# A change to a kernel

A Trainium2 kernel in raw Bass. Each change is traced through the code before it is run; then its result is given, and at the end why.

## The inputs

From the reference program:

~~~python
kernel_name = 'mk_conv_preact_d2_conv_nchw512_r2_31fa46'
~~~

The reference program's inputs, by name, type and shape:

~~~text
x: float32 [8, 256, 32, 32]
L0_conv_w_sta: float32 [128, 256, 1, 1]
L0_conv_b_sta: float32 [128]
L0_conv_w_cv1: float32 [256, 512, 1, 1]
L0_conv_b_cv1: float32 [256]
L0_conv_w_cv2: float32 [256, 512, 1, 1]
L0_conv_b_cv2: float32 [256]
L0_conv_w_cvend: float32 [256, 512, 1, 1]
L0_conv_b_cvend: float32 [256]
L0_conv_w_dwh: float32 [512, 1, 1, 3]
L0_conv_b_dwh: float32 [512]
L0_conv_w_dwv: float32 [512, 1, 3, 1]
L0_conv_b_dwv: float32 [512]
L0_conv_w_ddwh: float32 [512, 1, 1, 3]
L0_conv_b_ddwh: float32 [512]
L0_conv_w_ddwv: float32 [512, 1, 3, 1]
L0_conv_b_ddwv: float32 [512]
L0_conv_w_c1: float32 [512, 512, 1, 1]
L0_conv_b_c1: float32 [512]
L1_conv_w1: float32 [256, 256]
L1_conv_w2: float32 [256, 256]
~~~

## The kernel

This version passes the check below. Parts that the changes do not touch are left out, as marked.

~~~python
import math
import concourse.bass as bass
from concourse import mybir
from contextlib import ExitStack
F32 = mybir.dt.float32
F32R = mybir.dt.float32r
ALU = mybir.AluOpType
ACT = mybir.ActivationFunctionType
AX = mybir.AxisListType.X
P = 128
B = 8
C = 256
CT = C // P
H = W = 32
N = H * W
HALF = 512
C4 = 512
KT = C4 // P
LEVELS = 3
WP = W + 4
GROUP = C // 32
T_POOL = 0.9
EPS = 1e-6
K2 = 25
LOWEST = -3.4028235e38
# ... lines 26 to 33 stand in the diff
        self.sem, self.per, self.credit = sem, per, credit
    def at(self, image, k):
        return image * self.per + k + self.credit
class Steps:
    def __init__(self, eng, counted, image, k=0):
        self.eng, self.counted, self.image, self.k = eng, counted, image, k
    def did(self, ins):
        self.k += 1
        ins.then_inc(self.counted.sem, 1)
    def wait(self):
        self.eng.wait_ge(self.counted.sem, self.counted.at(self.image, self.k))
MIX = 8
def wait(eng, sig, image, k):
    eng.wait_ge(sig.sem, sig.at(image, k))
def image2d(ap):
    return ap.rearrange("p (h w) -> p h w", w=W)
class Chain:
    def __init__(self, ctx, nc):
        def sb(name, shape):
            return ctx.enter_context(nc.sbuf_tensor(name, shape, F32))
        def counted(name, per):
            return Signal(ctx.enter_context(nc.semaphore("chain_" + name)), per)
        self.nc = nc
        self.wide = sb("wide", [P, LEVELS + 1, N])
# ... lines 58 to 60 left out
        self.work_b = sb("work_b", [P, N])
        self.loaded = counted("loaded", 16)
        self.zeroed = counted("zeroed", LEVELS)
        self.done = counted("done", MIX * LEVELS)
        self.summed = counted("summed", 6 * LEVELS)
        self.turned = counted("turned", LEVELS)
# ... lines 67 to 72 stand in the diff
    def borrow(self, ctx):
        def sb(name, shape):
            return ctx.enter_context(self.nc.sbuf_tensor(name, shape, F32))
        self.zero = sb("zero", [P, H, WP])
        self.tall_sum = sb("tall_sum", [P, H + 4, W])
        self.sum_a = sb("sum_a", [P, (H + 2) * W])
        self.sum_b = sb("sum_b", [P, H, W])
    def inner(self, k):
        return image2d(self.wide[:, k])
# ... lines 82 to 87 left out
    def zero_first(self, act):
        wait(act, self.loaded, 0, 16)
        self.zero_level(0)
    def zero_next(self, act, level):
        wait(act, self.done, 0, MIX * level)
        act.sem_inc(self.gate, 1)
        self.zero_level(level)
    def zero_level(self, level):
        self.nc.scalar.copy(self.zero[:, :, 2:2 + W], self.inner(level)).then_inc(self.zeroed.sem, 1)
    def turned_hi(self, act, i, level, slot, hi):
        wait(act, self.turned, i, level + 1)
        self.nc.scalar.copy(hi, slot).then_inc(self.hi_done.sem, 1)
    def turned_lo(self, dve, i, level, slot, hi, lo):
        wait(dve, self.hi_done, i, level + 1)
        self.nc.vector.tensor_tensor(lo, slot, hi.bitcast(F32), ALU.subtract).then_inc(self.lo_done.sem, 1)
# ... lines 103 to 125 left out
    def maxima(self, dve, i, level, *steps):
        src, pairs, tall = self.inner(level), self.pairs, self.tall
        m4, four = image2d(self.work_b[:, :]), image2d(self.work_a[:, 0:N])
        mv = self.work_a[:, :].rearrange("p (h w) -> p h w", w=W)
        for step in steps or range(MIX - 1):
            own = Steps(dve, self.done, i, MIX * level + step)
            if step == 0:
                wait(dve, self.loaded, i, 16)
# ... lines 134 to 148 left out
    def column_maxima(self, dve, i, level):
        self.maxima(dve, i, level, *range(4, MIX - 1))
    def larger(self, own, out, in0, in1, first=False):
        if not first:
            own.wait()
        own.did(self.nc.vector.tensor_tensor(out, in0, in1, ALU.max))
    def mixture(self, dve, i, level, sums):
        own = Steps(dve, self.done, i, MIX * level + MIX - 1)
        own.wait()
# ... lines 158 to 163 stand in the diff
    def mixture_of_boxes(self, dve, i, level, slot):
        wait(dve, self.boxed, i, level + 1)
        self.mixture(dve, i + 1, level, image2d(slot))
class Pooled:
    ORDER = (0, 2, 1, 3)
# ... lines 169 to 175 stand in the diff
        self.stored = [ctx.enter_context(nc.semaphore(f"stored{n}")) for n in range(B)]
        self.hi_done = Signal(ctx.enter_context(nc.semaphore("pooled_hi")), KT)
        self.lo_done = Signal(ctx.enter_context(nc.semaphore("pooled_lo")), KT)
        self.levels = levels.rearrange("(l b) p n -> b p l n", b=B)
    def load_second(self, sp, i):
        sp.dma_start(self.second[:, :], self.levels[i, :, 2]).then_inc(self.second_in.sem, 16)
    def load_others(self, sp, i):
        sp.dma_start(self.shared[:, 2:4].bitcast(F32), self.levels[i, :, 1:LEVELS + 1:2]).then_inc(self.others_in.sem, 16)
    def hi(self, k):
        return {0: self.other[:, 2], 1: self.shared[:, 0], 2: self.other[:, 0], 3: self.shared[:, 1]}[k]
    def lo(self, k):
        return {0: self.other[:, 3], 1: self.shared[:, 2], 2: self.other[:, 1], 3: self.shared[:, 3]}[k]
    def raw(self, k):
        if k == 0:
            return self.chain.inner(0)
        return image2d(self.second[:, :] if k == 2 else self.lo(k).bitcast(F32))
    def split_hi(self, act, i, n):
        k = self.ORDER[n]
        wait(act, {0: self.chain.loaded, 2: self.second_in}.get(k, self.others_in), i, 16)
        self.nc.scalar.copy(image2d(self.hi(k)), self.raw(k)).then_inc(self.hi_done.sem, 1)
    def split_lo(self, dve, i, n):
        k = self.ORDER[n]
        wait(dve, self.hi_done, i, n + 1)
        self.nc.vector.tensor_tensor(image2d(self.lo(k)), self.raw(k), image2d(self.hi(k)).bitcast(F32),
                                     ALU.subtract).then_inc(self.lo_done.sem, 1)
def phase_a(nc, x, w, consts, keep, levels, x_all, rmc, box, chain, pooled):
    with ExitStack() as ctx:
        def sb(name, shape, dt=F32):
            return ctx.enter_context(nc.sbuf_tensor(name, shape, dt))
        def sem(name):
            return ctx.enter_context(nc.semaphore(name))
        xn = sb("xn", [P, 2, CT, N])
        w_sta = sb("w_sta", [P, CT, P])
        box_raw = sb("box_raw", [P, 8 * W])
        raw = {}
        for k, (first, end, lo, hi) in STAGED.items():
            raw[k] = x_all[:, first:end, 1, lo:hi]
        def flat(tile, k):
            return tile[:, :, :].rearrange("p (n t) o -> p n (t o)", n=STAGED[k][1] - STAGED[k][0])
        stats = sb("stats", [P, B, CT, 2, 6])
        mv = sb("mv", [P, B * CT, 2])
        dev = sb("dev", [P, B * CT])
        spread = sb("spread", [P, B * CT])
        rstd = sb("rstd", [P, B * CT])
        shift = sb("shift", [P, B * CT])
        ps = ctx.enter_context(nc.psum_tensor("ps_a", [P, 2, N], F32))
# ... lines 222 to 228 stand in the diff
        mean_done = sem("a_mean_done")
        dev_done = sem("a_dev_done")
        var_done = sem("a_var_done")
        eps_done = sem("a_eps_done")
        rstd_done = sem("a_rstd_done")
        shift_done = sem("a_shift_done")
        scaled_done = sem("a_scaled_done")
# ... lines 236 to 241 left out
        stored = pooled.stored
        block = ctx.enter_context(nc.Block())
        x_v = x.rearrange("b (t p) h w -> b p t (h w)", p=P)
        group = B // 2
        def of_group(g):
            return slice(g * group * CT, (g + 1) * group * CT)
        def rows(k):
            return w[k].rearrange("(t p) o -> p t o", p=P)
        @block.sync
        def _(sp):
# ... lines 252 to 269 stand in the diff
                     (keep["columns"][:, :], w["columns"]), (keep["ident"][:, :], consts["ident"])]
            for dst, src in loads:
                act.dma_start(dst, src).then_inc(sta_in, 16)
            nc.scalar.preload_act_table_set(SILU)
            act.wait_ge(sta_in, 16 * len(loads))
# ... lines 275 to 278 left out
            def split(k):
                act.wait_ge(weights_in[k], 16 * (STAGED[k][1] - STAGED[k][0]))
                nc.scalar.copy(flat(keep[k + "_hi"], k), raw[k]).then_inc(split_done, 1)
            for n in range(3):
                silu(n)
# ... lines 284 to 292 stand in the diff
            split("cvend")
            silu(5)
            split("c1")
# ... lines 296 to 301 stand in the diff
        @block.tensor
        def _(pe):
            def statistics(g):
                pe.wait_ge(mv_done, (g + 1) * group * CT)
                nc.tensor.matmul(ps_mean[:, of_group(g)], keep["group"][:, :], mv[:, of_group(g), 0],
                                 start=True, stop=True).then_inc(mean_done, 1)
                pe.wait_ge(dev_done, 3 * (g + 1))
                nc.tensor.matmul(ps_var[:, of_group(g)], keep["group"][:, :], spread[:, of_group(g)],
                                 start=True, stop=True).then_inc(var_done, 1)
            def convolve(n, u):
                pe.wait_ge(xn_done, CT * n + CT)
                pe.wait_ge(stem_done, n + 1)
                for h in range(2):
                    for k in range(CT):
                        last = nc.tensor.matmul(ps[:, u, h * HALF:(h + 1) * HALF], w_sta[:, k, :],
                                                xn[:, u, k, h * HALF:(h + 1) * HALF], start=(k == 0), stop=(k == CT - 1))
                last.then_inc(sta_done, 1)
# ... lines 319 to 321 left out
            for n in range(group - 1):
                convolve(n, n % 2)
            statistics(1)
            convolve(group - 1, (group - 1) % 2)
            with pe.Fori(group // 2, B // 2) as pair:
# ... lines 327 to 329 left out
        def _(pool):
# ... lines 331 to 337 left out
            def low_parts(names):
                for k in names:
                    pool.wait_ge(split_done, list(SPLIT).index(k) + 1)
                    nc.gpsimd.tensor_tensor(flat(keep[k + "_lo"], k), raw[k], flat(keep[k + "_hi"], k).bitcast(F32),
                                            ALU.subtract).then_inc(low_done, 1)
            inverse_deviations(0)
# ... lines 344 to 350 stand in the diff
                dve.wait_ge(x_in[i], 16)
                for t in range(CT):
                    for h in range(2):
                        nc.vector.bn_stats(stats[:, i, t, h, :], x_all[:, i, t, h * HALF:(h + 1) * HALF]).then_inc(stats_done, 1)
            def deviations(g):
                part = of_group(g)
                dve.wait_ge(stats_done, (g + 1) * group * CT * 2)
                for i in range(g * group, (g + 1) * group):
# ... lines 359 to 361 left out
                dve.wait_ge(mv_done, (g + 1) * group * CT)
                nc.vector.tensor_tensor(dev[:, part], mv[:, part, 0], ps_mean[:, part], ALU.subtract).then_inc(dev_done, 1)
                dve.wait_ge(dev_done, 3 * g + 1)
                nc.vector.tensor_tensor(dev[:, part], dev[:, part], dev[:, part], ALU.mult).then_inc(dev_done, 1)
                dve.wait_ge(dev_done, 3 * g + 2)
                nc.vector.tensor_tensor(spread[:, part], dev[:, part], mv[:, part, 1], ALU.add).then_inc(dev_done, 1)
                dve.wait_ge(var_done, g + 1)
                nc.vector.tensor_scalar(spread[:, part], ps_var[:, part], 1e-5, None, ALU.add).then_inc(eps_done, 1)
            def shifts(g):
                part = of_group(g)
                dve.wait_ge(rstd_done, g + 2)
                nc.vector.scalar_tensor_tensor(shift[:, part], ps_mean[:, part], -1.0, rstd[:, part], ALU.mult, ALU.mult).then_inc(shift_done, 1)
                dve.wait_ge(shift_done, g + 1)
            def normalise(n):
                u = n % 2
                dve.wait_ge(sta_done, n + 1)
                for t in range(CT):
                    at = n * CT + t
                    nc.vector.tensor_scalar(xn[:, u, t], x_all[:, n, t], rstd[:, at:at + 1], shift[:, at:at + 1],
# ... lines 381 to 385 left out
            for i in range(group):
                take_stats(i)
            deviations(0)
            take_stats(group)
# ... lines 390 to 392 left out
            for i in range(group + 1, B):
                take_stats(i)
                if i - group + 1 < group:
# ... lines 396 to 402 left out
            between = ((2, 3), (4,), (5, 6))
# ... lines 404 to 411 left out
def box_sum(nc, pe, box, out, hi, lo, lo_ready):
    rows, bank = P // W, HALF // W
    started = set()
    for part in (hi, lo):
        if part is lo:
            pe.wait_ge(*lo_ready)
        for k in range(N // P):
            first, end = max(rows * k - 2, 0), min(rows * k + rows + 2, H)
            for b in range(first // bank, (end - 1) // bank + 1):
                r0, r1 = max(first, b * bank), min(end, (b + 1) * bank)
                c0 = (r0 - (rows * k - 2)) * W
                last = nc.tensor.matmul(out[:, r0 * W:r1 * W], part[:, k * P:(k + 1) * P],
# ... lines 424 to 427 left out
def box_sum_whole(nc, pe, box, out, whole):
    rows, bank = P // W, HALF // W
    started = set()
    for k in range(N // P):
        first, end = max(rows * k - 2, 0), min(rows * k + rows + 2, H)
        for b in range(first // bank, (end - 1) // bank + 1):
            r0, r1 = max(first, b * bank), min(end, (b + 1) * bank)
            c0 = (r0 - (rows * k - 2)) * W
            last = nc.tensor.matmul(out[:, r0 * W:r1 * W], whole[:, k * P:(k + 1) * P],
# ... lines 437 to 441 left out
def phase_b(nc, keep, levels, x_all, rmc, box, chain, pooled):
    with ExitStack() as ctx:
        def sb(name, shape, dt=F32):
            return ctx.enter_context(nc.sbuf_tensor(name, shape, dt))
        def sem(name):
            return ctx.enter_context(nc.semaphore("b_" + name))
# ... lines 448 to 460 left out
        ps_t = ctx.enter_context(nc.psum_tensor("ps_t", [P, N], F32))
        ps_e = ctx.enter_context(nc.psum_tensor("ps_e", [P, 2, N], F32))
        ps_ey = ctx.enter_context(nc.psum_tensor("ps_ey", [P, N], F32))
# ... lines 464 to 478 left out
        def _(sp):
            for m in range(total):
                sp.wait_ge(y_done, m + 1)
                sp.dma_start(levels[m + B], y[m % B]).then_inc(stored[m % B], 16)
                if m == B + 1:
                    sp.wait_ge(stored[0], 16 * 3)
                    pooled.load_second(sp, 0)
                if m == 2 * B + 1:
                    sp.wait_ge(stored[0], 16 * 4)
                    pooled.load_others(sp, 0)
        @block.tensor
        def _(pe):
            def turn(m):
# ... lines 492 to 495 left out
                for k in range(N // P):
                    cols = slice(k * P, (k + 1) * P)
                    last = nc.tensor.transpose(ps_t[:, cols], y[m % B][:, cols], keep["ident"][:, :])
                last.then_inc(turned, 1)
# ... lines 500 to 504 left out
            def sum_ey(m):
# ... lines 506 to 511 left out
                if m in WHOLE:
                    last = box_sum_whole(nc, pe, box, ps_ey, ey[m % 2])
                else:
                    last = box_sum(nc, pe, box, ps_ey, ey_hi[:, m % 2], ey_lo[:, m % 2], (ey_lo_done, splits(m) + 1))
                last.then_inc(sum_ey_done, 1)
            def spread_max(level):
                pe.wait_ge(tile_max_done, level + 1)
                nc.tensor.matmul(ps_e[:, 1, 0:P], tile_max[:, level:level + 1].to_broadcast([P, P]), keep["ident"][:, :],
                                 start=True, stop=True).then_inc(spread_done, 1)
# ... lines 521 to 533 left out
        def _(act):
            def exponent(m):
# ... lines 536 to 542 left out
                nc.scalar.copy(e_hi[:, u], e[u]).then_inc(e_hi_done, 1)
            def product_hi(m):
# ... lines 545 to 547 left out
                nc.scalar.copy(ey_hi[:, m % 2], ey[m % 2]).then_inc(ey_hi_done, 1)
# ... lines 549 to 577 left out
        def _(pool):
            def e_low(m):
                u = m % 2
                pool.wait_ge(e_hi_done, m + 1)
                nc.gpsimd.tensor_tensor(e_lo[:, u], e[u], e_hi[:, u].bitcast(F32), ALU.subtract).then_inc(e_lo_done, 1)
            def product_low(m):
                u = m % 2
                pool.wait_ge(ey_hi_done, splits(m) + 1)
                nc.gpsimd.tensor_tensor(ey_lo[:, u], ey[u], ey_hi[:, u].bitcast(F32), ALU.subtract).then_inc(ey_lo_done, 1)
# ... lines 587 to 595 left out
        def _(dve):
# ... lines 597 to 606 left out
            def improve(m):
# ... lines 608 to 611 left out
                nc.vector.scalar_tensor_tensor(newton, ps_e[:, u], 2.0, r[u], ALU.subtract, ALU.mult).then_inc(newton_done, 1)
# ... lines 613 to 632 left out
            for s in range(-1, total):
# ... lines 634 to 645 left out
                    chain.maxima(dve, 0, 1, s)
                if s == 8:
                    chain.mixture_of_sums(dve, 1)
                if 9 <= s < 15:
                    chain.maxima(dve, 0, 2, s - 9)
                if s == 17:
# ... lines 652 to 658 stand in the diff
    for k, n in COLUMNS.items():
        keep[k] = keep["columns"][:, at:at + n]
        at += n
    keep["taps"] = keep["taps"].rearrange("p (s t k) -> p s t k", s=STAGES, t=KT)
    keep["b_taps"] = keep["b_taps"].rearrange("p (s t) -> p s t", s=STAGES)
    for k, (tiles, cols) in SPLIT.items():
        for part in ("_hi", "_lo"):
            keep[k + part] = ctx.enter_context(nc.sbuf_tensor("k_" + k + part, [P, tiles, cols], F32R))
    return keep
def constants():
    import numpy as np
    ident = np.eye(P, dtype=np.float32)
    group = np.kron(np.eye(P // GROUP), np.full((GROUP, GROUP), 1.0 / GROUP)).astype(np.float32)
    near_x = np.abs(np.arange(W)[:, None] - np.arange(W)[None, :]) <= 2
    near_r = np.abs(np.arange(P // W)[:, None] + 2 - np.arange(8)[None, :]) <= 2
    return {"ident": ident, "group": group, "box": np.kron(near_r, near_x).astype(np.float32)}
def columns(inputs):
# ... lines 676 to 678 left out
    cols = [tiles(inputs["L0_conv_b_" + k]) for k in ("sta", "cv1", "cv2", "cvend", "c1")]
    names = ("dwh", "dwv", "ddwh", "ddwv")
    cols += [inputs["L0_conv_w_" + k].reshape(KT, P, 3).transpose(1, 0, 2).reshape(P, -1) for k in names]
    cols += [tiles(inputs["L0_conv_b_" + k]) for k in names]
    return np.ascontiguousarray(np.concatenate(cols, axis=1))
TILES = N // P
# ... lines 685 to 687 left out
def phase_c(nc, x, out, keep, levels, box, chain, pooled):
    with ExitStack() as ctx:
        def sb(name, shape, dt=F32):
            return ctx.enter_context(nc.sbuf_tensor(name, shape, dt))
        def signal(name, per, credit=0):
            return Signal(ctx.enter_context(nc.semaphore("c_" + name)), per, credit)
# ... lines 694 to 702 stand in the diff
        q_hi, q_lo = q_all[:, 0:CT], q_all[:, CT:KT]
# ... lines 704 to 709 stand in the diff
        zt_hi, zt_lo = sb("zt_hi", [P, N], F32R), sb("zt_lo", [P, N], F32R)
        minus_max = sb("c_minus_max", [P, TILES])
        row_sum = sb("row_sum", [P, TILES])
        row_inv = sb("row_inv", [P, TILES])
        stats = sb("c_stats", [P, CT, 2, 6])
# ... lines 715 to 720 left out
        slots = [ctx.enter_context(nc.psum_tensor(f"slot{n}", [P, N], F32)) for n in range(3)]
        ps_o = ctx.enter_context(nc.psum_tensor("ps_o", [P, HALF], F32))
        ps_ot = ctx.enter_context(nc.psum_tensor("ps_ot", [P, HALF], F32))
        x_loaded = signal("x_loaded", 16)
        stored = signal("stored", 16)
        cv = signal("cv", 2 * CT)
# ... lines 727 to 731 left out
        c1 = signal("c1", KT)
# ... lines 733 to 735 left out
        cvend = signal("cvend", CT)
# ... lines 737 to 760 left out
        stats_gate = ctx.enter_context(nc.semaphore("c_gate"))
# ... lines 762 to 770 left out
        def slot_uses(conv, attn, chained):
            uses = [("cv", k) for k in range(2 * CT)] if conv else []
# ... lines 773 to 815 left out
        def _(sp):
            def load_chain(i):
                sp.dma_start(chain.wide[:, 0], levels[i]).then_inc(chain.loaded.sem, 16)
            def step(i, conv, attn, chained):
                if chained:
                    wait(sp, cv, i, 2 * CT)
                    load_chain(i + 1)
                    if attn:
                        wait(sp, turned, i - 1, TILES)
                    pooled.load_second(sp, i + 1)
                if attn:
                    wait(sp, result, i - 1, TILES)
                    sp.dma_start(out_v[i - 1], x1[:, :, :]).then_inc(stored.sem, 16)
                    wait(sp, stored, i - 1, 16)
                if conv:
                    sp.dma_start(x1[:, :, :], x_v[i]).then_inc(x_loaded.sem, 16)
                if chained:
                    wait(sp, c1, i, KT)
                    pooled.load_others(sp, i + 1)
            for n in range(B):
                sp.wait_ge(pooled.stored[n], 16 * (LEVELS + 1))
            steps(sp, step)
# ... lines 838 to 845 left out
        def _(pe):
            def released(use, i, own):
                kind, k = use
                image = i if own else i - 1
                return {"cv": (y_ready, image, k + 1), "c1": (gated, image, k + 1), "ce": (ended, image, k + 1),
                        "qv": (qv_lo, i - 1, k + 1), "s": (prob_done, i - 1, k + 1), "t": (pt_lo_done, i - 1, k + 1),
                        "zt": (chain.lo_done, image, k + 1), "zb": (chain.done, image + 1, MIX * (k + 1))}[kind]
            def step(i, conv, attn, chained):
                uses, slots_of = slot_uses(conv, attn, chained), slot_plan(conv, attn, chained)
                before = slot_uses(True, True, conv)
                def claim(kind, k):
                    n = uses.index((kind, k))
                    if n >= 3:
                        wait(pe, *released(uses[n - 3], i, True))
                    elif attn:
                        wait(pe, *released(before[n - 3], i, False))
                    return slots_of[kind, k]
                def turn_level(level):
                    wait(pe, *((chain.done, i + 1, MIX * level) if level else (chain.loaded, i + 1, 16)))
                    slot = claim("zt", level)
                    for m in range(N // P):
                        last = nc.tensor.transpose(slot[:, cols(m)], chain.wide[:, level, cols(m)], keep["ident"][:, :])
                    last.then_inc(chain.turned.sem, 1)
                def box_level(level):
                    wait(pe, chain.hi_done, i, level + 1)
# ... lines 871 to 892 stand in the diff
                    for at, (n, (weights, inputs, ready)) in enumerate(uses):
                        k = order[n]
                        if m == 0:
                            ready(n)
                        for h in range(2):
# ... lines 898 to 903 stand in the diff
                def when(sig):
                    return lambda n: wait(pe, sig, i, n + 1)
# ... lines 906 to 911 stand in the diff
                    for n, k in enumerate(ORDER):
                        for part, (name, inputs, done) in enumerate((("c1_hi", a_hi, a_hi_done), ("c1_lo", a_hi, a_hi_done),
                                                                     ("c1_hi", a_lo, a_lo_done))):
                            wait(pe, done, i, n + 1)
                            for m in ms:
                                for h in range(2):
                                    hs = slice(h * HALF, (h + 1) * HALF)
                                    last = nc.tensor.matmul(slot[m][:, hs], keep[name][:, k, cols(m)], inputs[:, k, hs],
                                                            start=(n == 0 and part == 0), stop=(n == KT - 1 and part == 2))
                                if n == KT - 1 and part == 2:
                                    last.then_inc(c1.sem, 1)
                def split_product(out, pairs, lo_ready=None):
                    parts = [(lh, rh) for lh, ll, rh, rl in pairs] + [(ll, rh) for lh, ll, rh, rl in pairs] \
                        + [(lh, rl) for lh, ll, rh, rl in pairs]
                    for n, (lhs, rhs) in enumerate(parts):
                        if n == 2 * len(pairs) and lo_ready:
                            lo_ready()
                        last = nc.tensor.matmul(out, lhs, rhs, start=(n == 0), stop=(n == len(parts) - 1))
                    return last
                def score(t):
                    wait(pe, qv_lo, i - 1, 2)
                    slot = claim("s", t)
                    for h in range(2):
                        hs = slice(h * HALF, (h + 1) * HALF)
                        last = split_product(slot[:, hs], [(q_hi[:, k, cols(t)], q_lo[:, k, cols(t)], f_hi[:, k, hs], f_lo[:, k, hs])
                                                           for k in range(CT)])
                    last.then_inc(scores.sem, 1)
                def turn(t):
                    wait(pe, prob_done, i - 1, t + 1)
                    slot = claim("t", t)
                    for m in range(N // P):
                        last = nc.tensor.transpose(slot[:, cols(m)], prob[:, cols(m)], keep["ident"][:, :])
                    last.then_inc(turned.sem, 1)
                def mix(t):
# ... lines 946 to 949 left out
                    split_product(ps_o[:, 0:C], [(pt_hi[:, t % 2, cols(m)], pt_lo[:, t % 2, cols(m)], v_hi[:, m], v_lo[:, m])
                                                 for m in range(N // P)]).then_inc(pv.sem, 1)
                def turn_back(t):
# ... lines 953 to 955 left out
                    for d in range(CT):
                        last = nc.tensor.transpose(ps_ot[:, cols(d)], mixed[:, t % 2, cols(d)], keep["ident"][:, :])
                    last.then_inc(back.sem, 1)
                def group_sums(rhs, ps, sig):
                    nc.tensor.matmul(ps[:, 0:CT], keep["group"][:, :], rhs, start=True, stop=True).then_inc(sig.sem, 1)
                def means():
                    wait(pe, bn, i - 1, 4 + CT)
                    group_sums(mv[:, :, 0], ps_o, group_mean)
                def variances():
                    wait(pe, norm, i - 1, 3)
                    group_sums(spread[:, :], ps_ot, group_var)
# ... lines 967 to 973 stand in the diff
                if attn:
                    variances()
                if conv:
                    cv1(1)
                if attn:
                    wait(pe, f_hi_done, i - 1, CT)
                    for m in range(CT):
                        slot = claim("qv", m)
                        for h in range(2):
                            hs = slice(h * HALF, (h + 1) * HALF)
                            last = split_product(slot[:, hs], [(keep["w1_hi"][:, k, cols(m)], keep["w1_lo"][:, k, cols(m)],
                                                                f_hi[:, k, hs], f_lo[:, k, hs]) for k in range(CT)],
                                                 lo_ready=lambda: wait(pe, f_lo_done, i - 1, CT))
                        last.then_inc(qv.sem, 1)
                    for half in range(2):
                        slot = claim("qv", 2 + half)
                        for m in range(4):
                            px = cols(4 * half + m)
                            last = split_product(slot[:, m * C:(m + 1) * C], [(f_hi[:, k, px], f_lo[:, k, px], keep["w2_hi"][:, k],
                                                                              keep["w2_lo"][:, k]) for k in range(CT)])
                        last.then_inc(qv.sem, 1)
# ... lines 995 to 1021 left out
                        product_split("c1", m, "c1", tiles_of(a_hi), tiles_of(a_lo), c1, ORDER, when(a_hi_done), when(a_lo_done))
# ... lines 1023 to 1037 left out
        def _(act):
            def step(i, conv, attn, chained):
                def silu_cv(k):
                    c = ORDER[k]
                    wait(act, cv, i, k + 1)
                    bias = keep["b_cv1"][:, c:c + 1] if c < CT else keep["b_cv2"][:, c - CT:c - CT + 1]
                    nc.scalar.activation(y[:, c], slots_of["cv", k][:, :], ACT.Silu, bias=bias).then_inc(y_ready.sem, 1)
# ... lines 1045 to 1051 left out
                def exponent(t):
# ... lines 1053 to 1055 left out
                    else:
                        wait(act, pooled.lo_done, i - 1, 2)
                    nc.scalar.activation(prob[:, :], slots_of["s", t][:, :], ACT.Exp, bias=minus_max[:, t:t + 1],
                                         accum_out=row_sum[:, t:t + 1]).then_inc(prob_done.sem, 1)
                def turned_hi(t):
                    wait(act, turned, i - 1, t + 1)
                    nc.scalar.copy(pt_hi[:, t % 2], slots_of["t", t][:, :]).then_inc(pt_hi_done.sem, 1)
                def inputs_hi(n):
                    wait(act, taps, i, finished(n, STAGES - 1, attn))
                    nc.scalar.copy(a_hi[:, ORDER[n]], a[:, ORDER[n]]).then_inc(a_hi_done.sem, 1)
                def gated_hi(m):
                    wait(act, gated, i, m + 1)
                    nc.scalar.copy(y_hi[:, m], y[:, m]).then_inc(y_hi_done.sem, 1)
                def scale_mixed(t):
                    wait(act, pv, i - 1, t + 1)
                    wait(act, inverse, i - 1, t + 1)
                    nc.scalar.activation(mixed[:, t % 2], ps_o[:, 0:C], ACT.Copy, scale=row_inv[:, t:t + 1]).then_inc(mixed_done.sem, 1)
                slots_of = slot_plan(conv, attn, chained)
                def level_hi(level):
# ... lines 1075 to 1090 left out
                if attn:
                    for t in range(CT):
# ... lines 1093 to 1096 left out
                        nc.scalar.copy(f_hi[:, t], a[:, t]).then_inc(f_hi_done.sem, 1)
# ... lines 1098 to 1102 left out
                if attn:
                    for k in range(4):
                        wait(act, qv, i - 1, k + 1)
                        src = slots_of["qv", k][:, :]
                        if k < 2:
                            nc.scalar.activation(q_hi[:, k], src, ACT.Copy, scale=C ** -0.5).then_inc(qv_hi.sem, 1)
                        else:
                            nc.scalar.copy(v_all[:, k - 2], src).then_inc(qv_hi.sem, 1)
# ... lines 1111 to 1114 left out
                if attn:
                    if conv:
                        centre_tap(BEFORE)
                    for t in range(TILES):
# ... lines 1119 to 1125 left out
                        if chained and t == TURN_AT + 1:
                            level_hi(0)
# ... lines 1128 to 1140 left out
                if conv:
                    gated_hi(0)
                    if chained and attn:
                        level_hi(1)
                    gated_hi(1)
                    if chained and not attn:
                        level_hi(1)
                    gated_hi(2)
                    gated_hi(3)
                if chained:
                    wait(act, c1, i, KT)
                    pooled.split_hi(act, i + 1, 0)
                    pooled.split_hi(act, i + 1, 1)
                if conv:
                    for m in range(CT):
                        wait(act, cvend, i, m + 1)
                        nc.scalar.activation(a[:, m], slots_of["ce", m][:, :], ACT.Silu, bias=keep["b_cvend"][:, m:m + 1]).then_inc(ended.sem, 1)
                        if chained and m == 0:
# ... lines 1159 to 1168 stand in the diff
            def step(i, conv, attn, chained):
                def outer_taps(n):
                    c, s, src, dst = stage(n, attn)
                    wait(dve, taps_centre, i, n + 1)
                    src, dst = image2d(src), image2d(dst)
# ... lines 1174 to 1183 left out
                def turned_lo(t):
                    wait(dve, pt_hi_done, i - 1, t + 1)
                    nc.vector.tensor_tensor(pt_lo[:, t % 2], slots_of["t", t][:, :], pt_hi[:, t % 2].bitcast(F32),
                                            ALU.subtract).then_inc(pt_lo_done.sem, 1)
# ... lines 1188 to 1191 left out
                    wait(dve, prob_done, i - 1, t + 1)
                    nc.vector.reciprocal(row_inv[:, t:t + 1], row_sum[:, t:t + 1]).then_inc(inverse.sem, 1)
                def add_attention(t):
                    wait(dve, back, i - 1, t + 1)
                    part = x1[:, :, t * P:(t + 1) * P]
# ... lines 1197 to 1202 stand in the diff
                    wait(dve, f_hi_done, i - 1, t + 1)
                    nc.vector.tensor_tensor(f_lo[:, t], a[:, t], f_hi[:, t].bitcast(F32), ALU.subtract).then_inc(f_lo_done.sem, 1)
                def gate(m):
                    wait(dve, c1, i, m + 1)
                    nc.vector.scalar_tensor_tensor(y[:, m], slots_of["c1", m][:, :], keep["b_c1"][:, m:m + 1], y[:, m],
                                                   ALU.add, ALU.mult).then_inc(gated.sem, 1)
                def gated_lo(m):
                    wait(dve, y_hi_done, i, m + 1)
                    nc.vector.tensor_tensor(y_lo[:, m], y[:, m], y_hi[:, m].bitcast(F32), ALU.subtract).then_inc(y_lo_done.sem, 1)
                def add_l0(m):
# ... lines 1213 to 1216 left out
                    for h in range(2):
                        nc.vector.bn_stats(stats[:, m, h, :], x1[:, m, h * HALF:(h + 1) * HALF]).then_inc(bn.sem, 1)
                def level_lo(level):
# ... lines 1220 to 1222 left out
                def level_maxima(level, *at):
                    chain.maxima(dve, i + 1, level, *at)
                slots_of = slot_plan(conv, attn, chained)
                before = iter(range(BEFORE if attn else KT * STAGES))
                if attn:
                    small = Steps(dve, norm, i - 1)
                    wait(dve, group_mean, i - 1, 1)
                    small.did(nc.vector.tensor_tensor(dev[:, :], mv[:, :, 0], ps_o[:, 0:CT], ALU.subtract))
# ... lines 1231 to 1263 left out
                if attn:
                    for k in range(4):
# ... lines 1266 to 1269 left out
                        if k < 2:
                            nc.vector.scalar_tensor_tensor(q_lo[:, k], src, C ** -0.5, q_hi[:, k].bitcast(F32),
                                                           ALU.mult, ALU.subtract).then_inc(qv_lo.sem, 1)
                        else:
                            nc.vector.tensor_tensor(v_all[:, CT + k - 2], src, v_all[:, k - 2].bitcast(F32),
                                                    ALU.subtract).then_inc(qv_lo.sem, 1)
# ... lines 1276 to 1309 left out
                if chained and attn:
                    level_lo(1)
# ... lines 1312 to 1316 left out
                if chained:
                    if not attn:
                        level_lo(1)
# ... lines 1320 to 1330 left out
                if chained:
# ... lines 1332 to 1335 left out
                    pooled.split_lo(dve, i + 1, 0)
                    pooled.split_lo(dve, i + 1, 1)
                    level_maxima(2, 3, 4)
                    level_lo(2)
                    pooled.split_lo(dve, i + 1, 2)
                    pooled.split_lo(dve, i + 1, 3)
# ... lines 1342 to 1344 left out
                if chained:
                    level_mixture(2)
                if conv:
                    add_l0(1)
                    wait(dve, bn, i, 4)
# ... lines 1350 to 1357 stand in the diff
        keep = kept_tensors(ctx, nc)
        chain = Chain(ctx, nc)
        pooled = Pooled(ctx, nc, levels, chain)
        box = ctx.enter_context(nc.sbuf_tensor("box", [P, 8 * W], F32R))
        with ExitStack() as stem_and_levels:
            chain.borrow(stem_and_levels)
            rmc = stem_and_levels.enter_context(nc.sbuf_tensor("rmc", [P, B], F32))
            x_all = stem_and_levels.enter_context(nc.sbuf_tensor("x_all", [P, B, CT, N], F32))
            phase_a(nc, x, w, consts, keep, levels, x_all, rmc, box, chain, pooled)
            phase_b(nc, keep, levels, x_all, rmc, box, chain, pooled)
        phase_c(nc, x, out, keep, levels, box, chain, pooled)
def kernel(**inputs):
    import numpy as np
# ... lines 1371 to 1377 stand in the diff
    for k in ("w1", "w2"):
        arrays["w_" + k] = np.ascontiguousarray(inputs["L1_conv_" + k].T)
    for k, v in constants().items():
        arrays["const_" + k] = v
    aps = {k: nc.dram_tensor("in_" + k, v.shape, F32, kind="ExternalInput").ap() for k, v in arrays.items()}
    levels = nc.dram_tensor("levels", ((LEVELS + 1) * B, P, N), F32, kind="Internal").ap()
    out = nc.dram_tensor("out", (B, C, H, W), F32, kind="ExternalOutput").ap()
# ... lines 1385 to 1390 left out
~~~

## The check

Each version is built for the chip and then run in the instruction-level simulator with its race detector on. The run must end, and the outputs must be finite and agree with the reference within bounds. A version can fail by a data race, a semaphore race, a deadlock, NaN or inf, wrong values, a read of memory that it has not written, or a refusal by the build. The simulator fills memory that was never written with NaN and refuses most reads of bytes that still belong to an earlier tile.

## Change 1, to the kernel above

~~~diff
--- before.py
+++ after.py
@@ -26,8 +26,8 @@
 STAGES = 4
 COLUMNS = {"b_sta": 1, "b_cv1": CT, "b_cv2": CT, "b_cvend": CT, "b_c1": KT,
            "taps": STAGES * KT * 3, "b_taps": STAGES * KT}
-SPLIT = {"w1": (CT, C), "w2": (CT, C), "cvend": (KT, C), "c1": (KT, C4), "cv2": (KT, C)}
-STAGED = {"w1": (0, 1, 0, 512), "w2": (0, 1, 512, 1024), "cvend": (1, 2, 0, 1024), "c1": (2, 4, 0, 1024), "cv2": (4, 5, 0, 1024)}
+SPLIT = {"w1": (CT, C), "w2": (CT, C), "cvend": (KT, C), "c1": (KT, C4), "cv2": (KT, C), "cv1": (KT, C)}
+STAGED = {"w1": (0, 1, 0, 512), "w2": (0, 1, 512, 1024), "cvend": (1, 2, 0, 1024), "c1": (2, 4, 0, 1024), "cv2": (4, 5, 0, 1024), "cv1": (5, 6, 0, 1024)}
 EXP_LN, SILU = "natural_log_exp_and_others", "silu_and_others"
 class Signal:
     def __init__(self, sem, per, credit=0):
@@ -67,6 +67,8 @@
         self.hi_done = counted("hi", LEVELS)
         self.lo_done = counted("lo", LEVELS)
         self.boxed = counted("boxed", LEVELS)
+        self.level_hi_done = counted("level_hi", LEVELS)
+        self.level_lo_done = counted("level_lo", LEVELS)
         self.borders = ctx.enter_context(nc.semaphore("chain_borders"))
         self.gate = ctx.enter_context(nc.semaphore("chain_gate"))
         self.n_borders = 2 + 2
@@ -158,6 +160,15 @@
         own.did(self.nc.vector.scalar_tensor_tensor(self.inner(level + 1), sums, (1.0 - T_POOL) / K2 / T_POOL,
                                                     image2d(self.work_b[:, :]), ALU.mult, ALU.add))
         own.wait()
+    def split_into(self, hi, lo):
+        self.hi, self.lo = hi, lo
+    def level_split_hi(self, act, i, level):
+        wait(act, self.done, i, MIX * level)
+        self.nc.scalar.copy(self.hi[:, level], self.wide[:, level]).then_inc(self.level_hi_done.sem, 1)
+    def level_split_lo(self, dve, i, level):
+        wait(dve, self.level_hi_done, i, level)
+        self.nc.vector.tensor_tensor(self.lo[:, level], self.wide[:, level], self.hi[:, level].bitcast(F32),
+                                     ALU.subtract).then_inc(self.level_lo_done.sem, 1)
     def mixture_of_sums(self, dve, level):
         wait(dve, self.summed, 0, 6 * (level + 1))
         self.mixture(dve, 0, level, self.sum_b[:, :, :])
@@ -169,7 +180,7 @@
     def __init__(self, ctx, nc, levels, chain):
         self.nc, self.chain = nc, chain
         self.second = ctx.enter_context(nc.sbuf_tensor("pooled", [P, N], F32))
-        self.shared = ctx.enter_context(nc.sbuf_tensor("q_all", [P, KT, N], F32R))
+        self.shared = ctx.enter_context(nc.sbuf_tensor("f_all", [P, KT, N], F32R))
         self.other = None
         self.second_in = Signal(ctx.enter_context(nc.semaphore("pooled_second_in")), 16)
         self.others_in = Signal(ctx.enter_context(nc.semaphore("pooled_others_in")), 16)
@@ -222,7 +233,7 @@
         ps_mean = ctx.enter_context(nc.psum_tensor("ps_mean", [P, HALF], F32))
         ps_var = ctx.enter_context(nc.psum_tensor("ps_var", [P, HALF], F32))
         x_in = [sem(f"a_x_in{i}") for i in range(B)]
-        sta_in, cv1_in, box_in = sem("a_sta_in"), sem("a_cv1_in"), sem("a_box_in")
+        sta_in, box_in = sem("a_sta_in"), sem("a_box_in")
         weights_in = {k: sem(f"a_{k}_in") for k in SPLIT}
         stats_done = sem("a_stats_done")
         mv_done = sem("a_mv_done")
@@ -252,18 +263,22 @@
             for i in range(B):
                 sp.dma_start(x_all[:, i], x_v[i]).then_inc(x_in[i], 16)
             sp.dma_start(box_raw[:, :], consts["box"]).then_inc(box_in, 16)
-            sp.dma_start(keep["cv1"][:, :, :], rows("cv1")).then_inc(cv1_in, 16)
-            for k in SPLIT:
+            def load_weights(k):
                 sp.wait_ge(xn_done, STAGED[k][1] * CT)
                 n = STAGED[k][1] - STAGED[k][0]
                 for j in range(n):
                     sp.dma_start(raw[k][:, j].rearrange("p (t o) -> p t o", o=SPLIT[k][1]),
                                  w[k].rearrange("(n t p) o -> n p t o", p=P, n=n)[j]).then_inc(weights_in[k], 16)
+            for k in SPLIT:
+                if k != "cv1":
+                    load_weights(k)
             for n in range(B):
                 sp.wait_ge(stem_done, n + 3)
                 if n == 0:
                     sp.dma_start(chain.wide[:, 0], x_all[:, 0, 0]).then_inc(chain.loaded.sem, 16)
                 sp.dma_start(levels[n], x_all[:, n, 0]).then_inc(stored[n], 16)
+                if n == 3:
+                    load_weights("cv1")
         @block.scalar
         def _(act):
             loads = [(keep["group"][:, :], consts["group"]), (w_sta[:, :, :], rows("sta")),
@@ -284,9 +299,6 @@
             act.wait_ge(chain.borders, chain.n_borders)
             chain.zero_first(act)
             silu(3)
-            act.wait_ge(cv1_in, 16)
-            for k in range(1, KT):
-                nc.scalar.mul(keep["cv1"][:, k], keep["cv1"][:, k], T_POOL ** k).then_inc(scaled_done, 1)
             split("w1")
             split("w2")
             silu(4)
@@ -296,6 +308,12 @@
             silu(6)
             split("cv2")
             silu(7)
+            act.wait_ge(weights_in["cv1"], 16)
+            for k in range(1, KT):
+                part = raw["cv1"][:, 0, k * C:(k + 1) * C]
+                nc.scalar.mul(part, part, T_POOL ** k).then_inc(scaled_done, 1)
+            act.wait_ge(scaled_done, KT - 1)
+            split("cv1")
             act.wait_ge(box_in, 16)
             nc.scalar.copy(box[:, :], box_raw[:, :]).then_inc(box_ready, 1)
             chain.zero_next(act, 1)
@@ -344,7 +362,7 @@
             inverse_deviations(1)
             chain.box_sums(pool, 0, 0)
             low_parts(("w1", "w2"))
-            low_parts(("cvend", "c1", "cv2"))
+            low_parts(("cvend", "c1", "cv2", "cv1"))
         @block.vector
         def _(dve):
             def take_stats(i):
@@ -652,7 +670,7 @@
                     chain.maxima(dve, 0, 2, 6)
                     chain.mixture_of_sums(dve, 2)
 def kept_tensors(ctx, nc):
-    shapes = {"ident": [P, P], "group": [P, P], "cv1": [P, KT, C],
+    shapes = {"ident": [P, P], "group": [P, P],
               "columns": [P, sum(COLUMNS.values())], "minus_half": [P, B * CT]}
     keep = {k: ctx.enter_context(nc.sbuf_tensor("k_" + k, v, F32)) for k, v in shapes.items()}
     at = 0
@@ -694,9 +712,9 @@
         y = sb("y", [P, KT, N])
         a = sb("a", [P, KT, N])
         x1 = sb("x1", [P, CT, N])
-        f_all = sb("f_all", [P, KT, N], F32R)
-        q_all = pooled.shared
-        pooled.other = f_all
+        f_all = pooled.shared
+        q_all = sb("q_all", [P, KT, N], F32R)
+        pooled.other = q_all
         v_all = sb("v_all", [P, KT, N], F32R)
         pt_all = sb("pt_all", [P, KT, N], F32R)
         f_hi, f_lo = f_all[:, 0:CT], f_all[:, CT:KT]
@@ -704,6 +722,7 @@
         v_hi, v_lo = (v_all[:, k:k + CT].rearrange("p t (m c) -> p (t m) c", c=C) for k in (0, CT))
         pt_hi, pt_lo = pt_all[:, 0:2], pt_all[:, 2:4]
         a_hi, a_lo, y_hi, y_lo = f_all, q_all, v_all, pt_all
+        chain.split_into(v_all, pt_all)
         prob = pooled.second
         mixed = sb("mixed", [P, 2, C])
         between = sb("between", [P, 2, N])
@@ -871,22 +890,11 @@
                     slot = claim("zb", level)
                     box_sum(nc, pe, box, slot, zt_hi, zt_lo,
                             (chain.lo_done.sem, chain.lo_done.at(i, level + 1))).then_inc(chain.boxed.sem, 1)
-                def cv1(m, between=None):
-                    slot = claim("cv", CT + m)
-                    for h in range(2):
-                        for k in range(KT):
-                            if m == 0 and h == 0 and k:
-                                wait(pe, chain.done, i, MIX * k)
-                            rows = chain.wide[:, k, h * HALF:(h + 1) * HALF]
-                            last = nc.tensor.matmul(slot[:, h * HALF:(h + 1) * HALF], keep["cv1"][:, k, cols(m)], rows,
-                                                    start=(k == 0), stop=(k == KT - 1))
-                        if h == 0 and between:
-                            between()
-                    last.then_inc(cv.sem, 1)
                 def cols(m):
                     return slice(m * P, (m + 1) * P)
-                def product_split(kind, m, name, hi, lo, sig, order, hi_ready, lo_ready):
+                def product_split(kind, m, name, hi, lo, sig, order, hi_ready, lo_ready, between=None):
                     slot = claim(kind, m)
+                    m = m % CT if kind == "cv" else m
                     w_hi, w_lo = keep[name + "_hi"][:, :, cols(m)], keep[name + "_lo"][:, :, cols(m)]
                     parts = ((w_hi, hi, hi_ready), (w_lo, hi, hi_ready), (w_hi, lo, lo_ready))
                     uses = [(n, part) for part in parts for n in range(KT - 1)] + [(KT - 1, part) for part in parts]
@@ -898,6 +906,8 @@
                             hs = slice(h * HALF, (h + 1) * HALF)
                             last = nc.tensor.matmul(slot[:, hs], weights[:, k], inputs(k)[:, hs],
                                                     start=(at == 0), stop=(at == len(uses) - 1))
+                        if between and at == len(uses) // 2:
+                            between()
                     last.then_inc(sig.sem, 1)
                 def tiles_of(t):
                     return lambda k: t[:, k]
@@ -906,6 +916,15 @@
                 def cv2(m):
                     product_split("cv", m, "cv2", pooled.hi, pooled.lo, cv, pooled.ORDER, when(pooled.hi_done),
                                   when(pooled.lo_done))
+                def cv1(m, between=None):
+                    def hi(k):
+                        return chain.hi[:, k] if k else pooled.hi(0)
+                    def lo(k):
+                        return chain.lo[:, k] if k else pooled.lo(0)
+                    def ready(sig):
+                        return lambda k: wait(pe, sig, i, k) if k else None
+                    product_split("cv", CT + m, "cv1", hi, lo, cv, range(KT), ready(chain.level_hi_done),
+                                  ready(chain.level_lo_done), between)
                 def c1_alone():
                     ms = range(KT - 1)
                     slot = [claim("c1", m) for m in ms]
@@ -967,7 +986,6 @@
                 if conv:
                     cv2(0)
                     cv2(1)
-                    wait(pe, chain.loaded, i, 16)
                     cv1(0, between=means if attn else None)
                 elif attn:
                     means()
@@ -1159,10 +1177,15 @@
                             level_hi(2)
                             pooled.split_hi(act, i + 1, 2)
                             pooled.split_hi(act, i + 1, 3)
+                if chained:
+                    for level in range(1, KT):
+                        chain.level_split_hi(act, i + 1, level)
             for n in range(B):
                 act.wait_ge(pooled.stored[n], 16 * (LEVELS + 1))
             for n in range(KT):
                 pooled.split_hi(act, 0, n)
+            for level in range(1, KT):
+                chain.level_split_hi(act, 0, level)
             steps(act, step)
         @block.vector
         def _(dve):
@@ -1197,6 +1220,8 @@
                     nc.vector.tensor_tensor(part, ps_ot[:, 0:C].rearrange("p (d n) -> p d n", d=CT), part, ALU.add).then_inc(result.sem, 1)
                 def inputs_lo(n):
                     k = ORDER[n]
+                    if n == 0:
+                        wait(dve, cv, i, 2 * CT)
                     wait(dve, a_hi_done, i, n + 1)
                     nc.vector.tensor_tensor(a_lo[:, k], a[:, k], a_hi[:, k].bitcast(F32), ALU.subtract).then_inc(a_lo_done.sem, 1)
                 def normalised_lo(t):
@@ -1350,8 +1375,13 @@
                     dve.sem_inc(stats_gate, 1)
                     for m in range(CT):
                         nc.vector.bn_aggr(mv[:, m, :], stats[:, m].rearrange("p h s -> p (h s)")).then_inc(bn.sem, 1)
+                if chained:
+                    for level in range(1, KT):
+                        chain.level_split_lo(dve, i + 1, level)
             for n in range(KT):
                 pooled.split_lo(dve, 0, n)
+            for level in range(1, KT):
+                chain.level_split_lo(dve, 0, level)
             steps(dve, step)
 def program(nc, x, w, consts, levels, out):
     with ExitStack() as ctx:
@@ -1371,7 +1401,7 @@
     import concourse.bacc as bacc
     from concourse.bass_utils import run_bass_kernel_spmd
     nc = bacc.Bacc("TRN2", target_bir_lowering=False, num_devices=1,
-                   dynamic_dma_scratch_size=8192)
+                   dynamic_dma_scratch_size=4096)
     arrays = {"x": np.ascontiguousarray(inputs["x"]), "columns": columns(inputs)}
     for k in ("sta", "cv1", "cv2", "cvend", "c1"):
         arrays["w_" + k] = np.ascontiguousarray(inputs["L0_conv_w_" + k][:, :, 0, 0].T)
~~~

### Trace

1. The diff in order.
- `SPLIT`/`STAGED`: adds `cv1`, staged in `x_all[:, 5:6, 1, 0:1024]`.
- `Chain`: two new signals, period 3, plus `split_into`, `level_split_hi` and `level_split_lo`.
- `Pooled.shared` is renamed `f_all`. Phase C allocates `q_all` as `pooled.other`.
- Phase A: `cv1_in` goes. The cv1 DMA moves to SP's store loop at n == 3. Scaling happens in the staging bytes, then `split("cv1")`, and Pool makes the low part.
- `kept_tensors`: drops the F32 `cv1`.
- Phase C PE: `cv1` becomes a three-part split product. `product_split` gains `between` and `m % CT`. The waits on `chain.loaded` and `chain.done` go.
- Phase C ACT and DVE: level splits at step end and in the prelude, and a `cv` wait in `inputs_lo(0)`.
- `dynamic_dma_scratch_size` goes from 8192 to 4096.

2. Space. The new `k_cv1_hi` and `k_cv1_lo` take 2*4*256*4 = 8192 bytes per partition. The removed `cv1` took 4096, so the net is +4096. The scratch shrinks by 4096, which balances it. `f_all` and `q_all` have equal shape, so their swap costs nothing. No gpsimd DMA appears in the printed lines; the chain box sums and low parts are compute. Nothing shown is refused.

3. Is the staging region free when cv1 lands? The load waits `xn_done >= 6*CT = 12`, so image 5 has been normalised; those instructions read `x_all[:, 5, 0..1]` and come after its statistics. The stem result goes to `x_all[:, n, 0]`, as the store shows, while raw uses index 1. No other STAGED entry covers image 5. Row length is 4*256 = 1024, matching `o=256`, t=4, n=1.

4. Can that load stall? At n=3 SP waits `stem_done >= 6`, then xn_done 12. ACT waits for `weights_in["cv1"]` only after `silu(7)`, so images 4 to 7 do not depend on the load. SP then continues its stores. `box_ready` and `zero_next` come later, but SP's load needs neither. It closes.

5. Scaling: three muls over columns 256..1023, each incrementing `scaled_done`, then `act.wait_ge(scaled_done, KT - 1)` = 3, then the split. The old use also made three increments. The wait covers ACT's read after its own write. Pool's `low_parts` waits `split_done` 6, the index of cv1 plus one, and the splits run w1, w2, cvend, c1, cv2, cv1, matching SPLIT. The low part reads scaled raw minus hi, as required.

6. Who supplies cv1 level 0? `pooled.raw(0)` is `chain.inner(0)`, the same data the old product read from `wide[:, 0]`. `hi(0)` is `q_all[:, 2]`, `lo(0)` is `q_all[:, 3]`. `cv2(0)` runs first and waits `pooled.hi_done` and `pooled.lo_done` for all four n, so the removed loaded wait and the missing k=0 wait are covered.

7. Levels 1 to 3: `level_split_hi` waits `done` at image*24 + 8*level. For image 0 this is 8, 16, 24; for image 4 it is 104, 112, 120; for image 7 it is 176, 184, 192. It increments `level_hi_done` to image*3 + level. DVE and PE wait the same number. PE's `ready(n)` fires only when m == 0. Is m == 0 for claim index CT? After `claim`, `m % CT` turns 2 into 0, and 3 into 1, so waits run and the columns are right. `range(KT)` gives k = n.

8. The level copies live in `v_all[:, 1..3]` and `pt_all[:, 1..3]`. Are the old readers finished? Those are `y_hi` and `y_lo`, read by cvend. ACT places its split after the loop with `wait(act, cvend, i, m + 1)` for m=0,1, so cvend is complete. DVE's low split waits on that ACT copy, inheriting the order. DVE's `gated_lo` read of `y_hi` precedes `y_lo_done`, on which cvend depends.

9. Are the copies overwritten before cv1 reads them? In the next step v_all is written after `wait(act, qv, ...)`, and PE issues qv after `cv1(1)`. The Trainium skill's TensorE page says matmuls start and complete in program order, so a qv increment implies cv1 finished. `pt_hi` comes later, after `turned`. In step 0, `gated_hi` depends on c1, again later than cv1.

10. The swap. With attention, f_hi/f_lo overwrite f_all after normalisation, which needs `variances()`, issued between `cv1(0)` and `cv1(1)`. Could `cv1(1)` still read f_all? Besides its weights, its operands are q_all, v_all and pt_all only; f_all now holds levels 1 and 3 for cv2, finished before. q_hi and q_lo wait for qv, after cv1(1). The old mapping would have clashed here; the new one does not.

11. `a_lo` is q_all. `inputs_lo(0)` now waits `cv, i, 2*CT`, closing the write against cv1(1). Does that wait form a loop? cv1(1) needs slot release through `y_ready` from ACT, level lows issued at the previous step's end, and norm work issued earlier on DVE. None sits behind inputs_lo(0). Of the cv1 and cv2 reads, `a_hi` in f_all meets only those of cv2, as many as the former f_all had; the ACT lines placing it are left out.

12. Next-image loads. `load_others` writes `shared[:, 2:4]`, now f_all, after `wait(sp, c1, i, KT)`, so c1's a_hi reads are over. `split_hi` 0 and 1 write `q_all[:, 2]` and `[:, 0]` after the same c1 count. `split_hi` 2 and 3 write `f_all[:, 0:2]` after that on ACT. `raw(1)` and `raw(3)` resolve to `f_all[:, 2]` and `[:, 3]`, where the loads land. In phase B the same tensor is outer-allocated, so the early load for image 0 is held.

13. `wide` reuse: DVE overwrites levels 1 to 3 for the next image only after its own low split, which waited for ACT's read. `load_chain` waits `cv` complete, which follows the pooled splits of level 0. The tail of ACT waits done 24 for image i+1; DVE reaches `level_mixture(2)` needing box_level(2), whose ACT input `level_hi(2)` is issued earlier. No cycle.

14. `between`: twelve uses, so `means()` enters after use 6. It writes `ps_o`, a different PSUM tensor from the slot, so the slot's accumulation is untouched. Its `bn` wait of 4+CT is met before DVE's level lows, so order is consistent. All cv1 operands are F32R; three products keep hi*hi, lo*hi and hi*lo, leaving only lo*lo, so values stay close.

15. Weighing: no fault follows from the printed lines. The riskiest access is the a_lo write over `q_all[:, 2:4]` while `cv1(1)` reads level 0; `wait(dve, cv, i, 2 * CT)` closes it. Residual doubt lies in the left-out waits and in exact space. The forecast is a pass.

Verdict before the run: it passes the check (chance of passing: 83 in 100).

### Result

The version passed the check. It also gave the right result on a Trainium2 chip.

## Why change 1 passed

A near version failed with a data race:

~~~text
RaceCondition: Single-core race (core 0)
WRITE(q_all) without proper synchronization with prior op READ(q_all) which is PE instruction #1150, but this WRITE is only synchronized with PE instructions through #1143.
Prior Instruction I-2631 :  PE Matmult out=[dt.float32@slot0_set:[[1024, 128], [1, 512]]] in=[dt.float32r@q_all_set+2048:[[4096, 128], [1, 512]], dt.float32r@k_cv1_lo_set+128:[[1024, 128], [1, 128]]] start_tensor_calc=False stop_tensor_calc=False tile_size=(128, 128) tile_position=(0, 0) 
[cut]
~~~

From that version to this one:

~~~diff
--- before.py
+++ after.py
@@ -1221,4 +1221,6 @@
                 def inputs_lo(n):
                     k = ORDER[n]
+                    if n == 0:
+                        wait(dve, cv, i, 2 * CT)
                     wait(dve, a_hi_done, i, n + 1)
                     nc.vector.tensor_tensor(a_lo[:, k], a[:, k], a_hi[:, k].bitcast(F32), ALU.subtract).then_inc(a_lo_done.sem, 1)
~~~

The easiest place to break it is level 0 of the new split `cv1`. `pooled.other = q_all` makes `pooled.hi(0)` `q_all[:, 2]` and `pooled.lo(0)` `q_all[:, 3]`. The new `cv1` reads both, and `a_lo` is the same `q_all`, which `inputs_lo` writes on the Vector engine. The old `cv1` read `chain.wide`, so this pair did not exist there.

`wait(dve, cv, i, 2 * CT)` keeps it right. `cv` rises once per product, four per image, and the fourth increment belongs to the last matmul of `cv1(1)`. The Trainium skill's TensorE page says matmuls complete in program order, so this covers every earlier read.

The near version lacks only that wait. Its message names a read at `q_all_set+2048`, tile 2 of `q_all`, with `k_cv1_lo_set+128`: `cv1(1)`, k = 0, first half. The writer is not printed; it is likely `inputs_lo`, since only its wait differs. The message says that the write is synchronized with PE only through #1143, short of #1150, so the waits that were left, `a_hi_done` among them, did not cover the read. The rule comes from the message: a write on another engine needs a wait that covers the earlier read. The near version on a chip: not run.

The buffer swap also matters: `f_hi` and `f_lo` may be written before `cv1(1)` ends, but `f_all` holds none of its operands.

The trace in hindsight. "After use 6" in step 14 holds only when the uses are counted from zero: `at == len(uses) // 2` is `at == 6`, the seventh of twelve. Step 11 decided the case: it found the `a_lo` write over `q_all` and closed it with `wait(dve, cv, i, 2 * CT)`; step 15 rightly ranked this access the riskiest, and the near version's race confirms it. The recounted values hold: net +4096 bytes, `xn_done` 12, `done` 8/16/24, 104/112/120 and 176/184/192, twelve uses. Step 2 rested on an incomplete space sum and on printed lines only for Pool DMAs; steps 4, 11 and 13 leaned partly on left-out silu, slot and level lines. The pass settles the space, hang and accuracy doubts for the checker, and the right chip result supports them for that run.

To carry over. When a product's operands move into a buffer that another engine later reuses under a second name, list each alias's first write and check that its wait covers the last matmul of the new reader, not only the earlier ones.
